# Graph network layers: edge attention, GAT, tensor-product messages and propagation

A Trainium2 kernel in raw Bass, and a series of changes to it. Each change is traced through the code, then its result is given.

The kernel runs in stages, each with its own buffers, semaphores and one instruction stream per engine. `node_tables` walks 26 node tiles in 13 trips of two slots: the vector engine stages a tile, the tensor engine transposes and multiplies it, the scalar engine evacuates the transpose and the hidden product, the vector engine evacuates the rows, and sync stores them. `softmax_edges` and `tensor_edges` walk 104 groups of 512 edges in double-buffered slots, gather rows by index, build one-hot selectors with Abs and Relu, and sum messages per node in PSUM before adding them to `acc`. The softmax keeps a running maximum per destination through two scans, and the scatter stage adds edge weights into the dense matrix `d.A`, which `propagate` multiplies ten times. Inside a stage, ordering between engines comes from explicit semaphore waits; the counts are raised by `then_inc` on the producing instruction or by a separate `sem_inc`.

## The inputs

The reference program's inputs, by name, type and shape:

~~~text
x: float32 [3125, 128]
src: int32 [53125]
dst: int32 [53125]
edge_attr_9: float32 [53125, 9]
edge_weight: float32 [53125]
L0_gnn_W_in: float32 [128, 128]
L0_gnn_b_in: float32 [128]
L0_gnn_Wq: float32 [128, 128]
L0_gnn_bq: float32 [128]
L0_gnn_Wk: float32 [128, 128]
L0_gnn_bk: float32 [128]
L0_gnn_Wv: float32 [128, 128]
L0_gnn_bv: float32 [128]
L2_gnn_W: float32 [128, 128]
L2_gnn_att_src: float32 [4, 32]
L2_gnn_att_dst: float32 [4, 32]
L2_gnn_bias: float32 [128]
L2_gnn_gamma: float32 [128]
L2_gnn_beta: float32 [128]
L3_gnn_w0: float32 [32, 1, 32]
L3_gnn_w1: float32 [32, 1, 32]
L3_gnn_w2: float32 [32, 1, 32]
L3_gnn_w3: float32 [32, 1, 32]
L3_gnn_w4: float32 [32, 1, 32]
~~~

## The kernel

This version passes the check below. Parts that the changes do not touch are left out, as marked.

~~~python
import numpy as np
import concourse.bass as bass
from concourse import mybir
from contextlib import ExitStack
F32 = mybir.dt.float32
I32 = mybir.dt.int32
ALU = mybir.AluOpType
ACT = mybir.ActivationFunctionType
AX = mybir.AxisListType.X
P = 128
N = 3125
E = 53125
D = 128
G = 4
GE = G * P
NG = 2 * -(-E // (2 * GE))
EP = NG * GE
TN = -(-N // P)
NC = TN * P
TW = TN + 1
NP = TW * P
PAD_DST = NC - 1
MASK = 1.0e30
TRASH = NC * NC
EPS = 1.0e-5
STEPS = 10
ALPHA = 0.1
class Stage:
    def __init__(self, nc, name):
        self.nc, self.name, self.stack = nc, name, ExitStack()
    def __enter__(self):
        return self
    def __exit__(self, *error):
        return self.stack.__exit__(*error)
    def sb(self, name, shape, dtype=F32):
        return self.stack.enter_context(self.nc.sbuf_tensor(f"{self.name}_{name}", shape, dtype))
    def ps(self, name, shape):
        size = int(np.prod(shape[1:]))
        bank = self.stack.enter_context(self.nc.psum_tensor(f"{self.name}_{name}", [P, -(-size // 512) * 512], F32))
        dims = " ".join(f"d{k}" for k in range(1, len(shape)))
        sizes = {f"d{k}": shape[k] for k in range(2, len(shape))}
        return bank[0:shape[0], 0:size].rearrange(f"p ({dims}) -> p {dims}", **sizes)
    def sem(self, name):
        return self.stack.enter_context(self.nc.semaphore(f"{self.name}_{name}"))
    def block(self):
        return self.stack.enter_context(self.nc.Block())
def bc(ap, axis, n):
    shape = list(ap.shape)
    return ap.unsqueeze(axis).to_broadcast(shape[:axis] + [n] + shape[axis:])
def prepare(nc, d, c):
    with Stage(nc, "prep") as s:
# ... lines 52 to 65 left out
        def _(sp):
            sp.dma_start(cur[:], d.dst[1:EP + 1].rearrange("(p c) -> p c", p=P)).then_inc(loaded, 16)
            sp.dma_start(prv[:], d.dst[0:EP].rearrange("(p c) -> p c", p=P)).then_inc(loaded, 16)
            sp.dma_start(src[:], d.src.rearrange("(p c) -> p c", p=P)).then_inc(loaded, 16)
            sp.dma_start(c.bases[:], d.bases).then_inc(loaded, 16)
            sp.dma_start(c.x[:], d.x.rearrange("(t p) f -> p t f", p=P)).then_inc(loaded, 16)
            sp.wait_ge(zeroed, 2)
            for t in range(TN):
                rows = d.A[t * P * NC:(t + 1) * P * NC].rearrange("(p r) -> p r", p=P)
                sp.dma_start(rows, zeros[:]).then_inc(stored, 16)
            sp.dma_start(d.A[TRASH:TRASH + P].rearrange("(p r) -> p r", p=P), zeros[:, 0:1]).then_inc(stored, 16)
            sp.dma_start(d.brk[EP:EP + 1].rearrange("(p r) -> p r", p=1), end[:]).then_inc(stored, 16)
            sp.wait_ge(brk_ready, 1)
            sp.dma_start(d.brk[0:EP].rearrange("(p c) -> p c", p=P), brk[:]).then_inc(stored, 16)
            sp.wait_ge(key_ready, 1)
            sp.dma_start(d.key.rearrange("(p c) -> p c", p=P), key[:]).then_inc(stored, 16)
            sp.wait_ge(loaded, 80)
            sp.wait_ge(stored, 16 * (TN + 4))
        @block.gpsimd
        def _(pool):
            nc.gpsimd.memset(c.ident[:], 1.0).then_inc(ones, 1)
            nc.gpsimd.memset(c.lower[:], 1.0).then_inc(ones, 1)
            nc.gpsimd.iota(iota_i[:], pattern=[[1, P]], base=0, channel_multiplier=0).then_inc(iotas, 1)
            nc.gpsimd.iota(pid_i[:], pattern=[[0, 1]], base=0, channel_multiplier=1).then_inc(iotas, 1)
            pool.wait_ge(ones, 2)
            nc.gpsimd.affine_select(out=c.ident[:], in_=c.ident[:], compare_op=ALU.is_equal, fill=0.0,
                                    base=0, pattern=[[-1, P]], channel_multiplier=1).then_inc(made, 1)
            nc.gpsimd.affine_select(out=c.lower[:], in_=c.lower[:], compare_op=ALU.is_gt, fill=0.0,
                                    base=0, pattern=[[-1, P]], channel_multiplier=1).then_inc(made, 1)
            pool.wait_ge(made, 2)
        @block.vector
        def _(dve):
            nc.vector.memset(zeros[:], 0.0).then_inc(zeroed, 1)
            nc.vector.memset(end[:], -MASK).then_inc(zeroed, 1)
            dve.wait_ge(iotas, 2)
            nc.vector.tensor_copy(c.iota[:], iota_i[:]).then_inc(moved, 1)
            nc.vector.tensor_copy(c.pid[:], pid_i[:]).then_inc(moved, 1)
            dve.wait_ge(loaded, 80)
            nc.vector.tensor_tensor(brk[:], prv[:], cur[:], ALU.subtract).then_inc(moved, 1)
            dve.wait_ge(moved, 3)
            nc.vector.tensor_scalar(c.trash[:], c.pid[:], float(TRASH), None, ALU.add).then_inc(moved, 1)
            nc.vector.tensor_scalar(brk[:], brk[:], MASK, None, ALU.mult).then_inc(brk_ready, 1)
            nc.vector.scalar_tensor_tensor(key[:], cur[:], float(NC), src[:], ALU.mult,
                                           ALU.add).then_inc(key_ready, 1)
            dve.wait_ge(moved, 4)
def node_tables(nc, c, s, loads, fix, w_row, stores, hidden=None, b_row=None):
# ... lines 112 to 125 left out
    def _(sp):
        sp.wait_ge(cleared, 1)
        for tile, source in loads:
            sp.dma_start(tile, source).then_inc(loaded, 16)
        with sp.Fori(0, TW // 2) as i:
            for b in range(2):
                sp.wait_ge(rows_ready, i * 2 + (b + 1))
                for table, a, z in stores:
                    sp.dma_start(table[bass.ds((i * 2 + b) * P, P), :], rows[b][:, a:z]).then_inc(stored[b], 16)
        for b in range(2):
            sp.wait_ge(stored[b], 16 * len(stores) * (TW // 2 + 1))
    @block.vector
    def _(dve):
        count = [0]
        def chain(instruction):
            count[0] += 1
            instruction.then_inc(chained, 1)
            dve.wait_ge(chained, count[0])
        fix.clear(chain)
        dve.sem_inc(cleared, 1)
        dve.wait_ge(loaded, 16 * len(loads))
        fix.finish(chain)
        dve.sem_inc(weights, 1)
        for b in range(2):
            dve.sem_inc(stored[b], 16 * len(stores))
        with dve.Fori(0, TW // 2) as i:
            for b in range(2):
                t = i * 2 + b
                dve.wait_ge(transposed, t)
                nc.vector.tensor_copy(xs[b][:], c.x[:, bass.ds(t, 1), :]).then_inc(staged, 1)
                dve.wait_ge(multiplied, t + 1)
                dve.wait_ge(stored[b], (i + 1) * (16 * len(stores)))
                if b_row is None:
                    nc.vector.tensor_copy(rows[b][:], p_rows[b][:]).then_inc(rows_ready, 1)
                else:
                    nc.vector.tensor_tensor(rows[b][:], p_rows[b][:], b_row[:], ALU.add).then_inc(rows_ready, 1)
    @block.scalar
    def _(act):
        act.wait_ge(weights, 1)
        with act.Fori(0, TW // 2) as i:
            for b in range(2):
                act.wait_ge(transposed, i * 2 + (b + 1))
                nc.scalar.copy(xt[b][:], p_xt[b][:]).then_inc(xt_ready, 1)
                if hidden:
                    act.wait_ge(hid, i * 2 + (b + 1))
                    nc.scalar.activation(ht[b][:], p_ht[b][:], ACT.Identity, bias=hidden[1][:]).then_inc(ht_ready, 1)
    @block.tensor
    def _(pe):
        pe.wait_ge(weights, 1)
        with pe.Fori(0, TW // 2) as i:
            for b in range(2):
                t = i * 2 + b
                pe.wait_ge(staged, t + 1)
                nc.tensor.transpose(p_xt[b][:], xs[b][:], c.ident[:]).then_inc(transposed, 1)
                pe.wait_ge(xt_ready, t + 1)
                if hidden:
                    nc.tensor.matmul(p_ht[b][:], hidden[0][:], xt[b][:], start=True, stop=True).then_inc(hid, 1)
                    pe.wait_ge(ht_ready, t + 1)
                nc.tensor.matmul(p_rows[b][:], (ht if hidden else xt)[b][:], w_row[:], start=True,
                                 stop=True).then_inc(multiplied, 1)
class Fix:
    def __init__(self, clear, finish):
        self.clear, self.finish = clear, finish
def attention_tables(nc, d, c):
# ... lines 190 to 197 left out
        def finish(chain):
            chain(nc.vector.tensor_scalar(w_qkv[:, 0:D], w_qkv[:, 0:D], 0.25, None, ALU.mult))
            chain(nc.vector.tensor_scalar(b_qkv[:, 0:D], b_qkv[:, 0:D], 0.25, None, ALU.mult))
        node_tables(nc, c, s, loads, Fix(lambda chain: None, finish), w_qkv,
                    [(d.q_rows, 0, D), (d.kv_rows, D, 3 * D)], (w_in, b_in), b_qkv)
def gat_tables(nc, d, c):
    H, HD = 4, 32
# ... lines 205 to 213 left out
        def clear(chain):
            chain(nc.vector.memset(b0[:], 0.0))
            chain(nc.vector.tensor_copy(heads[:, 0:D], c.ident[:]))
            chain(nc.vector.memset(heads[:, D:], 0.0))
        node_tables(nc, c, s, loads, Fix(clear, lambda chain: None), heads,
                    [(d.xw_rows, 0, D + H), (d.dst_rows, D + H, D + 2 * H)], (w, b0))
U = 32
TPW = D + 7 * U
# ... lines 222 to 233 left out
        def clear(chain):
            chain(nc.vector.memset(w[:], 0.0))
            chain(nc.vector.memset(v2[:], 0.0))
        def finish(chain):
            chain(nc.vector.tensor_scalar(w[:, 0:U], w[:, 0:U], scale[0], None, ALU.mult))
            chain(nc.vector.tensor_scalar(w[:, U:D].rearrange("p (w i) -> p i w", i=3), v2[:], scale[2], None,
                                          ALU.mult))
            chain(nc.vector.tensor_scalar(sU, sU, scale[1], None, ALU.mult))
            for n in range(2):
                chain(nc.vector.tensor_scalar(sV[:, n], sV[:, n], scale[3 + n], None, ALU.mult))
        node_tables(nc, c, s, loads, Fix(clear, finish), w, [(d.tp_rows, 0, TPW)])
def softmax_edges(nc, d, c, name, H, window, table, V0, acc, scatter):
    dots = H == 8
    WD, TD, HD = window.shape[1], table.shape[1], D // H
    with Stage(nc, name) as s:
# ... lines 249 to 263 left out
        decay = s.sb("decay", [H, 1])
        decay_f = s.sb("decay_f", [P, 1])
        less = s.sb("less", [P, G, H])
        prob = s.sb("prob", [P, G, D])
        count = [s.sb(f"count{b}", [P, 2, G]) for b in two]
        msg = s.sb("msg", [P, G, D])
        spread = s.sb("spread", [H, P])
        p_exp = s.ps("p_exp", [P, G, WD])
        p_score = s.ps("p_score", [H, GE])
        p_top = s.ps("p_top", [P, G, H])
        p_decay = s.ps("p_decay", [P, 1])
        p_sum = s.ps("p_sum", [P, G, 2, P])
        if scatter:
            key_row = [s.sb(f"key_row{b}", [P, GE]) for b in two]
            wcol = [s.sb(f"wcol{b}", [P, G]) for b in two]
            key = s.sb("key", [P, G])
            same = s.sb("same", [P, G, P])
            repeats = s.sb("repeats", [P, G])
            first = s.sb("first", [P, G])
            to_f = s.sb("to_f", [P, G])
            to = [s.sb(f"to{b}", [P, G], I32) for b in two]
            add = [s.sb(f"add{b}", [P, G]) for b in two]
            p_add = s.ps("p_add", [P, G])
            same_ready, added, targets, added_up = (
                s.sem(n) for n in ("same_ready", "added", "targets", "added_up"))
        ready = [s.sem(f"ready{b}") for b in two]
        gathered = [s.sem(f"gathered{b}") for b in two]
        (passed, offsets, messages, done, picked, expanded, scored, flipped, topped, lowered, exped, weighed, summed, vec, spread_ready,
         awayed) = (s.sem(n) for n in ("passed", "offsets", "messages", "done", "picked", "expanded", "scored", "flipped", "topped", "lowered",
                                       "exped", "weighed", "summed", "vec", "spread_ready", "awayed"))
        LOADS = (3 + G + (2 if scatter else 0)) * 16
        VEC = 3 + G + (1 if dots else 5) + (G + 4 if scatter else 0)
        pattern = "p t (d h) -> p t d h" if dots else "p t (h d) -> p t h d"
        block = s.block()
        @block.sync
        def _(sp):
            with sp.Fori(0, NG // 2) as i:
                for b in two:
                    g = i * 2 + b
                    sp.wait_ge(done, g + 1)
                    sp.dma_start(cols[b][:], d.cols[bass.ds(g, 1), :, :]).then_inc(ready[b], 16)
                    sp.dma_start(dst_row[b][:], bc(d.dst[bass.ds(g * GE + 1, GE)], 0, P)).then_inc(ready[b], 16)
                    sp.dma_start(brk_row[b][:], bc(d.brk[bass.ds(g * GE, GE + 1)], 0, H)).then_inc(ready[b], 16)
                    if scatter:
                        sp.dma_start(key_row[b][:], bc(d.key[bass.ds(g * GE, GE)], 0, P)).then_inc(ready[b], 16)
                        sp.dma_start(wcol[b][:], d.wcol[bass.ds(g, 1), :, :]).then_inc(ready[b], 16)
                    for t in range(G):
                        base = sp.value_load(c.bases[0:1, bass.ds(g * G + t, 1)], min_val=0, max_val=NC - 1)
                        sp.dma_start(win[b][:, t, :], window[bass.ds(base, P), :]).then_inc(ready[b], 16)
        @block.gpsimd
        def _(pool):
            with pool.Fori(0, NG // 2) as i:
                for b in two:
                    g = i * 2 + b
                    pool.wait_ge(ready[b], (i + 1) * LOADS)
                    pool.sem_inc(passed, 1)
                    for t in range(G):
                        pool.indirect_dma_start(
                            gat[b][:, t, :], None, table,
                            bass.IndirectOffsetOnAxis(ap=cols[b][:, t:t + 1], axis=0)).then_inc(gathered[b], 16)
                    if scatter:
                        pool.wait_ge(targets, (g + 1) * 2)
                        for t in range(G):
                            pool.wait_ge(added_up, (g * G + t) * 16)
                            pool.sem_inc(passed, 1)
                            pool.indirect_dma_start(
                                d.A.rearrange("(n o) -> n o", o=1),
                                bass.IndirectOffsetOnAxis(ap=to[b][:, t:t + 1], axis=0),
                                add[b][:, t:t + 1], None, compute_op=ALU.add).then_inc(added_up, 16)
            if scatter:
                pool.wait_ge(added_up, NG * G * 16)
        @block.scalar
        def _(act):
            with act.Fori(0, NG // 2) as i:
                for b in two:
                    g = i * 2 + b
                    act.wait_ge(offsets, (g + 1) * 2)
                    act.wait_ge(ready[b], (i + 1) * LOADS)
                    for t in range(G):
                        nc.scalar.activation(away[:, 0, t * P:(t + 1) * P], dst_row[b][:, t * P:(t + 1) * P], ACT.Abs,
                                             bias=off[b][:, 1, t:t + 1]).then_inc(awayed, 1)
                        nc.scalar.activation(away[:, 1, t * P:(t + 1) * P], c.iota[:], ACT.Abs,
                                             bias=off[b][:, 0, t:t + 1]).then_inc(awayed, 1)
                    act.wait_ge(awayed, (g + 1) * 2 * G)
                    nc.scalar.activation(pick_t[b][:], away[:, 0, :].rearrange("p (t e) -> p t e", t=G), ACT.Relu,
                                         scale=-1.0, bias=1.0).then_inc(picked, 1)
                    if dots:
                        nc.scalar.activation(pick[b][:], away[:, 1, :].rearrange("p (t e) -> p t e", t=G), ACT.Relu,
                                             scale=-1.0, bias=1.0).then_inc(picked, 1)
                    else:
                        for t in range(G):
                            last = nc.scalar.activation(pick[b][:, t, :], away[:, 1, t * P:(t + 1) * P], ACT.Relu,
                                                        scale=count[b][:, 1, t:t + 1], bias=count[b][:, 0, t:t + 1])
                        last.then_inc(picked, 1)
                    act.wait_ge(picked, (g + 1) * 2)
                    act.wait_ge(topped, g + 1)
                    nc.scalar.activation(decay[:], step_up[:], ACT.Exp, scale=-1.0).then_inc(exped, 1)
                    act.wait_ge(lowered, g + 1)
                    nc.scalar.activation(
                        prob[:].rearrange(pattern, h=H), bc(less[:], 2, HD) if dots else bc(less[:], 3, HD),
                        ACT.Exp).then_inc(exped, 1)
        @block.vector
        def _(dve):
# ... lines 367 to 370 left out
            else:
                view, like = spread[:].rearrange("h (k d) -> h k d", k=H), bc(heads, 2, HD)
            nc.vector.tensor_copy(view, like).then_inc(spread_ready, 1)
            nc.vector.memset(top[1][:], -MASK).then_inc(spread_ready, 1)
            nc.vector.memset(acc[:], 0.0).then_inc(spread_ready, 1)
            dve.wait_ge(spread_ready, 3)
            with dve.Fori(0, NG // 2) as i:
                for b in two:
                    g = i * 2 + b
                    n = [0]
                    def step(instruction, wait=True):
                        n[0] += 1
                        instruction.then_inc(vec, 1)
                        if wait:
                            dve.wait_ge(vec, g * VEC + n[0])
                    src, dst, base, after = (cols[b][:, k * G:(k + 1) * G] for k in range(4))
                    dve.wait_ge(ready[b], (i + 1) * LOADS)
                    if not dots:
                        step(nc.vector.tensor_tensor(count[b][:, 1, :], after, dst, ALU.not_equal))
                        step(nc.vector.tensor_scalar(count[b][:, 0, :], count[b][:, 1, :], 1.0, None, ALU.add))
                        step(nc.vector.tensor_scalar(count[b][:, 1, :], count[b][:, 0, :], -1.0, None, ALU.mult))
                    nc.vector.tensor_tensor(off[b][:, 0, :], base, dst, ALU.subtract).then_inc(offsets, 1)
                    nc.vector.tensor_scalar(off[b][:, 1, :], base, c.pid[:], -1.0, ALU.add,
                                            ALU.mult).then_inc(offsets, 1)
                    dve.wait_ge(gathered[b], (i + 1) * G * 16)
                    if scatter:
# ... lines 397 to 407 left out
                        dve.wait_ge(added, g + 1)
                        nc.vector.tensor_tensor(add[b][:], p_add[:], wcol[b][:], ALU.add).then_inc(targets, 1)
                    dve.wait_ge(expanded, g + 1)
                    if dots:
                        step(nc.vector.tensor_tensor(prod[:], p_exp[:], gat[b][:, :, 0:D], ALU.mult))
                        nc.vector.tensor_reduce(score[b][:], prod[:].rearrange("p t (d h) -> p t h d", h=H), AX,
                                                ALU.add).then_inc(scored, 1)
                    else:
                        step(nc.vector.tensor_tensor(prod[:, :, 0:H], p_exp[:], gat[b][:, :, D:D + H], ALU.add))
                        step(nc.vector.tensor_scalar(prod[:, :, H:2 * H], prod[:, :, 0:H], 0.2, None, ALU.mult))
                        nc.vector.tensor_tensor(score[b][:], prod[:, :, 0:H], prod[:, :, H:2 * H],
                                                ALU.max).then_inc(scored, 1)
                    dve.wait_ge(flipped, g + 1)
                    step(nc.vector.tensor_tensor_scan(run[:], brk_row[b][:, 0:GE], p_score[:],
                                                      top[1 - b][:, GE - 1:GE], ALU.add, ALU.max))
                    step(nc.vector.tensor_tensor_scan(top[b][:, ::-1], brk_row[b][:, GE:0:-1], run[:, ::-1],
                                                      -MASK, ALU.add, ALU.max))
                    nc.vector.tensor_scalar(step_up[:], top[b][:, 0:1], top[1 - b][:, GE - 1:GE], 0.0,
                                            ALU.subtract, ALU.max).then_inc(topped, 1)
                    dve.wait_ge(weighed, 2 * g + 1)
                    nc.vector.tensor_tensor(less[:], score[b][:],
                                            p_top[:],
                                            ALU.subtract).then_inc(lowered, 1)
                    dve.wait_ge(exped, 2 * g + 2)
                    nc.vector.tensor_tensor(msg[:], gat[b][:, :, V0:V0 + D], prob[:], ALU.mult).then_inc(messages, 1)
                    dve.wait_ge(weighed, 2 * g + 2)
                    step(nc.vector.tensor_copy(decay_f[:], p_decay[:]))
                    dve.wait_ge(summed, g + 1)
                    for t in range(G):
                        base = dve.value_load(c.bases[0:1, bass.ds(g * G + t, 1)], min_val=0, max_val=NC - 1)
                        if t == 0:
                            at = acc[:, :, bass.ds(base, 1)]
                            step(nc.vector.tensor_scalar(at, at, decay_f[:], None, ALU.mult))
                        at = acc[:, :, bass.ds(base, P)]
                        instruction = nc.vector.tensor_tensor(at, at, p_sum[:, t, :, :], ALU.add)
                        if t < G - 1:
                            step(instruction)
                        else:
                            instruction.then_inc(done, 1)
                            dve.wait_ge(done, g + 3)
                    assert n[0] == VEC
        @block.tensor
        def _(pe):
            pe.wait_ge(spread_ready, 3)
            with pe.Fori(0, NG // 2) as i:
                for b in two:
                    g = i * 2 + b
                    pe.wait_ge(ready[b], (i + 1) * LOADS)
                    pe.wait_ge(picked, g * 2 + 1)
                    for t in range(G):
                        last = nc.tensor.matmul(p_exp[:, t, :], pick_t[b][:, t, :], win[b][:, t, :],
                                                start=True, stop=True)
                    last.then_inc(expanded, 1)
                    if scatter:
                        pe.wait_ge(same_ready, g + 1)
                        for t in range(G):
                            last = nc.tensor.matmul(p_add[:, t:t + 1], same[:, t, :], wcol[b][:, t:t + 1],
                                                    start=True, stop=True)
                        last.then_inc(added, 1)
                    pe.wait_ge(scored, g + 1)
                    for t in range(G):
                        last = nc.tensor.transpose(p_score[:, t * P:(t + 1) * P], score[b][:, t, :], c.ident[:])
                    last.then_inc(flipped, 1)
                    pe.wait_ge(topped, g + 1)
                    for t in range(G):
                        last = nc.tensor.matmul(p_top[:, t, :], top[b][:, t * P:(t + 1) * P], c.ident[0:H, 0:H],
                                                start=True, stop=True)
                    last.then_inc(weighed, 1)
                    pe.wait_ge(exped, 2 * g + 1)
                    nc.tensor.matmul(p_decay[:], spread[:], decay[:], start=True,
                                     stop=True).then_inc(weighed, 1)
                    pe.wait_ge(picked, g * 2 + 2)
                    pe.wait_ge(messages, g + 1)
                    for t in range(G):
                        nc.tensor.matmul(p_sum[:, t, 0, :], msg[:, t, :], pick[b][:, t, :], start=True, stop=True)
                        last = nc.tensor.matmul(p_sum[:, t, 1, :], prob[:, t, :], pick[b][:, t, :],
                                                start=True, stop=True)
                    last.then_inc(summed, 1)
def finish_layer(nc, d, c, name, divide=None, inner=None, out=None):
    with Stage(nc, name) as s:
# ... lines 488 to 499 left out
        def _(sp):
            if inner:
                for k in range(3):
                    sp.dma_start(rows[:, k, :], bc(inner[k], 0, P)).then_inc(loaded, 16)
            if out is not None:
                sp.wait_ge(ended, 1)
                whole = N // P
                sp.dma_start(out[0:whole * P, :].rearrange("(t p) f -> p t f", p=P),
                             c.x[:, 0:whole, :]).then_inc(stored, 16)
                sp.dma_start(out[whole * P:N, :], c.x[0:N - whole * P, whole, :]).then_inc(stored, 16)
                sp.wait_ge(stored, 32)
        @block.tensor
        def _(pe):
            pe.wait_ge(quotient, 1)
            for q, (a, z) in enumerate(quads):
                for t in range(a, z):
                    last = nc.tensor.transpose(p_t[q][:, t - a, :], c.acc[:, 0, t * P:(t + 1) * P], c.ident[:])
                last.then_inc(flipped, 1)
        @block.scalar
        def _(act):
            var = stats[:, 1, :]
            for k in range(2 if inner else 1):
                act.wait_ge(asked, k + 1)
                nc.scalar.activation(stats[:, 2, :], var, ACT.Sqrt).then_inc(rooted, 1)
        @block.vector
        def _(dve):
            count = [0]
            def chain(instruction):
                count[0] += 1
                instruction.then_inc(chained, 1)
                dve.wait_ge(chained, count[0])
            norms = [0]
            def layernorm():
                mean, var, std = (stats[:, k, :] for k in range(3))
                chain(nc.vector.tensor_reduce(mean, y[:], AX, ALU.add))
                chain(nc.vector.tensor_scalar(mean, mean, 1.0 / D, None, ALU.mult))
                chain(nc.vector.tensor_tensor(y[:], y[:], bc(mean, 2, D), ALU.subtract))
                chain(nc.vector.tensor_tensor(sq[:], y[:], y[:], ALU.mult))
                chain(nc.vector.tensor_reduce(var, sq[:], AX, ALU.add))
                nc.vector.tensor_scalar(var, var, 1.0 / D, EPS, ALU.mult, ALU.add).then_inc(asked, 1)
                norms[0] += 1
                dve.wait_ge(rooted, norms[0])
                chain(nc.vector.reciprocal(std, std))
                chain(nc.vector.tensor_tensor(y[:], y[:], bc(std, 2, D), ALU.mult))
            if divide is not None:
                chain(nc.vector.tensor_scalar(den, den, divide, 1.0e-30, ALU.add, ALU.max))
                chain(nc.vector.reciprocal(den, den))
                chain(nc.vector.tensor_tensor(yt, yt, den, ALU.mult))
            dve.sem_inc(quotient, 1)
            if inner:
                dve.wait_ge(loaded, 48)
            bias, gamma, beta = (bc(rows[:, k, :], 1, TN) for k in range(3))
            for q, (a, z) in enumerate(quads):
                dve.wait_ge(flipped, q + 1)
                other = bias[:, a:z, :] if inner else x[:, a:z, :]
                chain(nc.vector.tensor_tensor(y[:, a:z, :], p_t[q][:, 0:z - a, :], other, ALU.add))
            if inner:
                layernorm()
                chain(nc.vector.tensor_tensor(y[:], y[:], gamma, ALU.mult))
                chain(nc.vector.tensor_tensor(y[:], y[:], beta, ALU.add))
                chain(nc.vector.tensor_tensor(y[:], y[:], x, ALU.add))
            layernorm()
            chain(nc.vector.tensor_copy(x, y[:]))
            dve.sem_inc(ended, 1)
def propagate(nc, d, c):
    RING, KEEP = 4, 5
    CH = 512
    chunks = [(k, min(k + CH, NC)) for k in range(0, NC, CH)]
    assert (TN - KEEP) % RING == 0
    with Stage(nc, "prop") as s:
# ... lines 570 to 584 left out
        A = d.A[0:NC * NC].rearrange("(k p r) -> k p r", k=TN, p=P)
        @block.sync
        def _(sp):
            for k in range(KEEP):
                sp.dma_start(kept[:, k, :], A[k]).then_inc(kept_in, 16)
            for k in range(RING):
                sp.sem_inc(used[k], 1)
            with sp.Fori(0, STEPS) as i:
                for k in range(KEEP, TN):
                    slot, turn = (k - KEEP) % RING, (k - KEEP) // RING
                    sp.wait_ge(used[slot], i * turns + (turn + 1))
                    sp.dma_start(ring[slot][:], A[k]).then_inc(landed[slot], 16)
        @block.tensor
        def _(pe):
            for q, (a, z) in enumerate(quads):
                if q:
                    pe.wait_ge(x01_ready, q)
                for t in range(a, z):
                    last = nc.tensor.transpose(p_t[:, t - a, :], c.x[:, t, :], c.ident[:])
                last.then_inc(x_flipped, 1)
            pe.wait_ge(h_ready, len(quads))
            pe.wait_ge(x01_ready, len(quads))
            pe.wait_ge(kept_in, 16 * KEEP)
            with pe.Fori(0, STEPS) as i:
                for k in range(TN):
                    if k >= KEEP:
                        slot, turn = (k - KEEP) % RING, (k - KEEP) // RING
                        pe.wait_ge(landed[slot], (i * turns + (turn + 1)) * 16)
                    rows = kept[:, k, :] if k < KEEP else ring[slot][:]
                    for n, (a, z) in enumerate(chunks):
                        last = nc.tensor.matmul(p_h[:, a:z], h[:, k, :], rows[:, a:z], start=k == 0,
                                                stop=k == TN - 1)
                        if k == TN - 1:
                            last.then_inc(block_done, 1)
                    if KEEP <= k < TN - 1:
                        last.then_inc(used[slot], 1)
                    elif k == TN - 1:
                        pe.wait_ge(block_done, (i + 1) * len(chunks))
                        pe.sem_inc(used[slot], 1)
                for q, (a, z) in enumerate(quads):
                    pe.wait_ge(evacuated, i * len(chunks) + (z * P + CH - 1) // CH)
                    pe.wait_ge(h_ready, i * len(quads) + len(quads) + q)
                    for t in range(a, z):
                        last = nc.tensor.transpose(p_t[:, t - a, :], ht[:, t * P:(t + 1) * P], c.ident[:])
                    last.then_inc(flipped, 1)
                pe.wait_ge(h_ready, i * len(quads) + 2 * len(quads))
        @block.vector
        def _(dve):
            for q, (a, z) in enumerate(quads):
                dve.wait_ge(x_flipped, q + 1)
                nc.vector.tensor_scalar(x01[:, a * P:z * P], p_t[:, 0:z - a, :].rearrange("p t n -> p (t n)"),
                                        ALPHA, None, ALU.mult).then_inc(x01_ready, 1)
            with dve.Fori(0, STEPS) as i:
                for n, (a, z) in enumerate(chunks):
                    dve.wait_ge(block_done, i * len(chunks) + (n + 1))
                    nc.vector.scalar_tensor_tensor(ht[:, a:z], p_h[:, a:z], 1.0 - ALPHA, x01[:, a:z], ALU.mult,
                                                   ALU.add).then_inc(evacuated, 1)
        @block.scalar
        def _(act):
            for a, z in quads:
                nc.scalar.copy(h[:, a:z, :], c.x[:, a:z, :]).then_inc(h_ready, 1)
            with act.Fori(0, STEPS) as i:
                for q, (a, z) in enumerate(quads):
                    act.wait_ge(flipped, i * len(quads) + (q + 1))
                    nc.scalar.copy(h[:, a:z, :], p_t[:, 0:z - a, :]).then_inc(h_ready, 1)
def tensor_edges(nc, d, c):
    a, b6, c6 = 10 ** -0.5, 30 ** -0.5, 2 * 30 ** -0.5
    with Stage(nc, "tp") as s:
        two = range(2)
        NT = NG * G
        attr = s.sb("attr", [P, NT, 9])
        mat = s.sb("mat", [P, NT, 3, 3])
        cols = [s.sb(f"cols{b}", [P, 4 * G], I32) for b in two]
        gat = [s.sb(f"gat{b}", [P, G, TPW]) for b in two]
        off = [s.sb(f"off{b}", [P, G]) for b in two]
        away = s.sb("away", [P, GE])
        pick = [s.sb(f"pick{b}", [P, G, P]) for b in two]
        msg = [s.sb(f"msg{b}", [P, G, 5, P]) for b in two]
        p_sum = [s.ps(f"p_sum{b}", [P, G, P]) for b in two]
        attr_in, passed, chained, offsets, awayed, picked, messages, summed, done = (
            s.sem(n) for n in ("attr_in", "passed", "chained", "offsets", "awayed", "picked", "messages", "summed",
                               "done"))
        ready = [s.sem(f"ready{b}") for b in two]
        gathered = [s.sem(f"gathered{b}") for b in two]
        block = s.block()
        @block.sync
        def _(sp):
            sp.dma_start(attr[:], d.attr).then_inc(attr_in, 16)
            with sp.Fori(0, NG // 2) as i:
                for b in two:
                    g = i * 2 + b
                    sp.wait_ge(done, (g + 1) * G)
                    sp.dma_start(cols[b][:], d.cols[bass.ds(g, 1), :, :]).then_inc(ready[b], 16)
        @block.gpsimd
        def _(pool):
            with pool.Fori(0, NG // 2) as i:
                for b in two:
                    pool.wait_ge(ready[b], (i + 1) * 16)
                    pool.sem_inc(passed, 1)
                    for t in range(G):
                        pool.indirect_dma_start(
                            gat[b][:, t, :], None, d.tp_rows,
                            bass.IndirectOffsetOnAxis(ap=cols[b][:, t:t + 1], axis=0)).then_inc(gathered[b], 16)
        @block.scalar
        def _(act):
            with act.Fori(0, NG // 2) as i:
                for b in two:
                    g = i * 2 + b
                    act.wait_ge(offsets, g + 1)
                    for t in range(G):
                        nc.scalar.activation(away[:, t * P:(t + 1) * P], c.iota[:], ACT.Abs,
                                             bias=off[b][:, t:t + 1]).then_inc(awayed, 1)
                    act.wait_ge(awayed, (g + 1) * G)
                    nc.scalar.activation(pick[b][:], away[:].rearrange("p (t e) -> p t e", t=G), ACT.Relu,
                                         scale=-1.0, bias=1.0).then_inc(picked, 1)
                    act.wait_ge(picked, g + 1)
        @block.vector
        def _(dve):
            count = [0]
            def chain(instruction):
                count[0] += 1
                instruction.then_inc(chained, 1)
                dve.wait_ge(chained, count[0])
            dve.sem_inc(done, 2 * G)
            chain(nc.vector.memset(c.acc[:, 0, :], 0.0))
            for b in two:
                chain(nc.vector.memset(msg[b][:, :, 4, 0:U], 0.0))
            dve.wait_ge(attr_in, 16)
            y2 = [attr[:, :, 4 + j] for j in range(5)]
            for i, k, j, f in ((0, 1, 1, a), (1, 0, 1, a), (0, 2, 0, a), (2, 0, 0, a), (1, 2, 3, a), (2, 1, 3, a),
                               (1, 1, 2, c6), (0, 0, 2, -b6), (2, 2, 2, -b6)):
                chain(nc.vector.tensor_scalar(mat[:, :, i, k], y2[j], f, None, ALU.mult))
            for i, f in ((0, -a), (2, a)):
                chain(nc.vector.scalar_tensor_tensor(mat[:, :, i, i], y2[4], f, mat[:, :, i, i], ALU.mult, ALU.add))
            with dve.Fori(0, NG // 2) as i:
                for b in two:
                    g = i * 2 + b
                    dve.wait_ge(ready[b], (i + 1) * 16)
                    nc.vector.tensor_tensor(off[b][:], cols[b][:, 2 * G:3 * G], cols[b][:, G:2 * G],
                                            ALU.subtract).then_inc(offsets, 1)
                    dve.wait_ge(gathered[b], (i + 1) * G * 16)
                    y = attr[:, bass.ds(g * G, G), :]
                    m = mat[:, bass.ds(g * G, G), :, :]
                    row, o = gat[b], msg[b]
                    nc.vector.tensor_tensor(o[:, :, 0, :], row[:, :, 0:D], bc(y[:, :, 0], 2, D),
                                            ALU.mult).then_inc(messages, 1)
                    nc.vector.tensor_tensor(o[:, :, 1, U:].rearrange("p t (w k) -> p t w k", k=3),
                                            bc(row[:, :, D:D + U], 3, 3), bc(y[:, :, 1:4], 2, U),
                                            ALU.mult).then_inc(messages, 1)
                    nc.vector.tensor_tensor(o[:, :, 1:4, 0:U],
                                            row[:, :, D + U:D + 4 * U].rearrange("p t (j w) -> p t j w", j=3),
                                            bc(y[:, :, 1:4], 3, U), ALU.mult).then_inc(messages, 1)
                    for j in range(3):
                        v = row[:, :, D + (4 + j) * U:D + (5 + j) * U]
                        nc.vector.tensor_tensor(o[:, :, 2 + j, U:].rearrange("p t (w k) -> p t w k", k=3),
                                                bc(v, 3, 3), bc(m[:, :, j, :], 2, U),
                                                ALU.mult).then_inc(messages, 1)
                for b in two:
                    g = i * 2 + b
                    dve.wait_ge(summed, g + 1)
                    for t in range(G):
                        base = dve.value_load(c.bases[0:1, bass.ds(g * G + t, 1)], min_val=0, max_val=NC - 1)
                        at = c.acc[:, 0, bass.ds(base, P)]
                        nc.vector.tensor_tensor(at, at, p_sum[b][:, t, :], ALU.add).then_inc(done, 1)
                        dve.wait_ge(done, g * G + (2 * G + t + 1))
        @block.tensor
        def _(pe):
            with pe.Fori(0, NG // 2) as i:
                for b in two:
                    g = i * 2 + b
                    pe.wait_ge(picked, g + 1)
                    pe.wait_ge(messages, (g + 1) * 6)
                    for t in range(G):
                        for k in range(5):
                            last = nc.tensor.matmul(p_sum[b][:, t, :], msg[b][:, t, k, :], pick[b][:, t, :],
                                                    start=k == 0, stop=k == 4)
                    last.then_inc(summed, 1)
class Names:
    pass
_IN = ["x", "src", "dst", "bases", "cols", "wcol", "attr", "W_in", "b_in", "Wq", "bq", "Wk", "bk", "Wv", "bv", "W2",
       "att_src", "att_dst", "bias", "gamma", "beta", "w0", "w1", "w2", "w3", "w4"]
def build(nc, args, out, upto=99):
    d, c = Names(), Names()
    for name, ap in args.items():
        d.__dict__[name] = ap
    d.w = [args[f"w{k}"] for k in range(5)]
    def scratch(name, shape):
        return nc.dram_tensor(f"scratch_{name}", shape, F32, kind="Internal").ap()
    d.A = scratch("A", (NC * NC + P,))
    d.brk = scratch("brk", (EP + 1,))
    d.key = scratch("key", (EP,))
    d.q_rows = scratch("q_rows", (NP, D))
    d.kv_rows = scratch("kv_rows", (NP, 2 * D))
    d.xw_rows = scratch("xw_rows", (NP, D + 4))
    d.dst_rows = scratch("dst_rows", (NP, 4))
# ... lines 780 to 812 left out
    def by_group(v):
        return v.reshape(NG, G, P).transpose(0, 2, 1)
# ... lines 815 to 828 left out
def kernel(**inputs):
# ... lines 830 to 833 left out
    args = {k: nc.dram_tensor(f"in_{k}", v.shape, mybir.dt.from_np(v.dtype), kind="ExternalInput").ap()
            for k, v in arrays.items()}
    out = nc.dram_tensor("out", (N, D), F32, kind="ExternalOutput").ap()
# ... lines 837 to 840 left out
~~~

## The check

Each version is built for the chip and then run in the instruction-level simulator with its race detector on. The run must end, and the outputs must be finite and agree with the reference within bounds. A version can fail by a data race (a PSUM bank conflict among them), a semaphore race, a deadlock, NaN or inf, wrong values, a read of memory that it has not written, or a refusal by the build. The simulator fills memory that was never written with NaN and refuses most reads of bytes that still belong to an earlier tile.

## Change 1, to the kernel above

This one passes the check and is taken as given; a later change starts from it.

~~~diff
--- before.py
+++ after.py
@@ -288,8 +288,8 @@
                 s.sem(n) for n in ("same_ready", "added", "targets", "added_up"))
         ready = [s.sem(f"ready{b}") for b in two]
         gathered = [s.sem(f"gathered{b}") for b in two]
-        (passed, offsets, messages, done, picked, expanded, scored, flipped, topped, lowered, exped, weighed, summed, vec, spread_ready,
-         awayed) = (s.sem(n) for n in ("passed", "offsets", "messages", "done", "picked", "expanded", "scored", "flipped", "topped", "lowered",
+        (offsets, messages, done, picked, expanded, scored, flipped, topped, lowered, exped, weighed, summed, vec, spread_ready,
+         awayed) = (s.sem(n) for n in ("offsets", "messages", "done", "picked", "expanded", "scored", "flipped", "topped", "lowered",
                                        "exped", "weighed", "summed", "vec", "spread_ready", "awayed"))
         LOADS = (3 + G + (2 if scatter else 0)) * 16
         VEC = 3 + G + (1 if dots else 5) + (G + 4 if scatter else 0)
@@ -316,7 +316,6 @@
                 for b in two:
                     g = i * 2 + b
                     pool.wait_ge(ready[b], (i + 1) * LOADS)
-                    pool.sem_inc(passed, 1)
                     for t in range(G):
                         pool.indirect_dma_start(
                             gat[b][:, t, :], None, table,
@@ -325,7 +324,6 @@
                         pool.wait_ge(targets, (g + 1) * 2)
                         for t in range(G):
                             pool.wait_ge(added_up, (g * G + t) * 16)
-                            pool.sem_inc(passed, 1)
                             pool.indirect_dma_start(
                                 d.A.rearrange("(n o) -> n o", o=1),
                                 bass.IndirectOffsetOnAxis(ap=to[b][:, t:t + 1], axis=0),
@@ -661,8 +659,8 @@
         pick = [s.sb(f"pick{b}", [P, G, P]) for b in two]
         msg = [s.sb(f"msg{b}", [P, G, 5, P]) for b in two]
         p_sum = [s.ps(f"p_sum{b}", [P, G, P]) for b in two]
-        attr_in, passed, chained, offsets, awayed, picked, messages, summed, done = (
-            s.sem(n) for n in ("attr_in", "passed", "chained", "offsets", "awayed", "picked", "messages", "summed",
+        attr_in, chained, cleared, offsets, awayed, picked, messages, summed, done = (
+            s.sem(n) for n in ("attr_in", "chained", "cleared", "offsets", "awayed", "picked", "messages", "summed",
                                "done"))
         ready = [s.sem(f"ready{b}") for b in two]
         gathered = [s.sem(f"gathered{b}") for b in two]
@@ -680,7 +678,6 @@
             with pool.Fori(0, NG // 2) as i:
                 for b in two:
                     pool.wait_ge(ready[b], (i + 1) * 16)
-                    pool.sem_inc(passed, 1)
                     for t in range(G):
                         pool.indirect_dma_start(
                             gat[b][:, t, :], None, d.tp_rows,
~~~

## Change 2, on top of change 1

~~~diff
--- before.py
+++ after.py
@@ -35,11 +35,7 @@
     def sb(self, name, shape, dtype=F32):
         return self.stack.enter_context(self.nc.sbuf_tensor(f"{self.name}_{name}", shape, dtype))
     def ps(self, name, shape):
-        size = int(np.prod(shape[1:]))
-        bank = self.stack.enter_context(self.nc.psum_tensor(f"{self.name}_{name}", [P, -(-size // 512) * 512], F32))
-        dims = " ".join(f"d{k}" for k in range(1, len(shape)))
-        sizes = {f"d{k}": shape[k] for k in range(2, len(shape))}
-        return bank[0:shape[0], 0:size].rearrange(f"p ({dims}) -> p {dims}", **sizes)
+        return self.stack.enter_context(self.nc.psum_tensor(f"{self.name}_{name}", shape, F32))
     def sem(self, name):
         return self.stack.enter_context(self.nc.semaphore(f"{self.name}_{name}"))
     def block(self):
@@ -468,8 +464,8 @@
                     last.then_inc(flipped, 1)
                     pe.wait_ge(topped, g + 1)
                     for t in range(G):
-                        last = nc.tensor.matmul(p_top[:, t, :], top[b][:, t * P:(t + 1) * P], c.ident[0:H, 0:H],
-                                                start=True, stop=True)
+                        last = nc.tensor.transpose(p_top[:, t, :], top[b][:, t * P:(t + 1) * P],
+                                                   c.ident[0:H, 0:H])
                     last.then_inc(weighed, 1)
                     pe.wait_ge(exped, 2 * g + 1)
                     nc.tensor.matmul(p_decay[:], spread[:], decay[:], start=True,
~~~

The change makes `Stage.ps` allocate each PSUM tensor at its own shape instead of rounding it up to whole banks, and fills `p_top` with `transpose` instead of `matmul`. Two things are to be checked: whether PSUM tensors are placed so that no output crosses a bank and no two engines meet in one, and whether `transpose` with `c.ident[0:H, 0:H]` leaves the same values in `p_top`.

At H = 8, `p_top` holds 32 floats per partition and `p_decay` one. The tensor engine may write `p_decay` while the vector engine reads `p_top` for `less`, so the two need different banks. PSUM tensors that live together get disjoint bank ranges from the allocator, so a tensor of a few bytes still opens its own bank. `p_exp`, `p_score`, `p_top`, `p_decay` and, with `scatter`, `p_add` take one bank each and `p_sum` two, at most seven of eight. Starting on bank edges, the outputs keep inside: 128 floats per piece in `p_score` and `p_sum`, four pieces to a 512-float bank.

The TensorE page of the Trainium skill gives a transpose as `in.T @ identity`. Here `top[b][:, t * P:(t + 1) * P]` is [H, 128] and `c.ident[0:H, 0:H]` is [H, H], so the result is the same [128, H] product that the matmul formed. Operands and output are fp32, each column is written once per group, and nothing accumulates onto it. `last.then_inc(weighed, 1)` still follows the fourth piece, so the waits at `2 * g + 1` keep their meaning.

Verdict: it passes the check.

Result: the version passed the check.

## Change 3, to the kernel above

~~~diff
--- before.py
+++ after.py
@@ -151,7 +151,7 @@
         with dve.Fori(0, TW // 2) as i:
             for b in range(2):
                 t = i * 2 + b
-                dve.wait_ge(transposed, t)
+                dve.wait_ge(transposed, t + 1)
                 nc.vector.tensor_copy(xs[b][:], c.x[:, bass.ds(t, 1), :]).then_inc(staged, 1)
                 dve.wait_ge(multiplied, t + 1)
                 dve.wait_ge(stored[b], (i + 1) * (16 * len(stores)))
@@ -164,7 +164,7 @@
         act.wait_ge(weights, 1)
         with act.Fori(0, TW // 2) as i:
             for b in range(2):
-                act.wait_ge(transposed, i * 2 + (b + 1))
+                act.wait_ge(transposed, i * 2 + (b + 2))
                 nc.scalar.copy(xt[b][:], p_xt[b][:]).then_inc(xt_ready, 1)
                 if hidden:
                     act.wait_ge(hid, i * 2 + (b + 1))
@@ -172,6 +172,7 @@
     @block.tensor
     def _(pe):
         pe.wait_ge(weights, 1)
+        pe.sem_inc(transposed, 1)
         with pe.Fori(0, TW // 2) as i:
             for b in range(2):
                 t = i * 2 + b
@@ -323,15 +324,14 @@
                             bass.IndirectOffsetOnAxis(ap=cols[b][:, t:t + 1], axis=0)).then_inc(gathered[b], 16)
                     if scatter:
                         pool.wait_ge(targets, (g + 1) * 2)
+                        pool.sem_inc(passed, 1)
                         for t in range(G):
-                            pool.wait_ge(added_up, (g * G + t) * 16)
-                            pool.sem_inc(passed, 1)
                             pool.indirect_dma_start(
                                 d.A.rearrange("(n o) -> n o", o=1),
                                 bass.IndirectOffsetOnAxis(ap=to[b][:, t:t + 1], axis=0),
                                 add[b][:, t:t + 1], None, compute_op=ALU.add).then_inc(added_up, 16)
-            if scatter:
-                pool.wait_ge(added_up, NG * G * 16)
+                            pool.wait_ge(added_up, (g * G + (t + 1)) * 16)
+                            pool.sem_inc(passed, 1)
         @block.scalar
         def _(act):
             with act.Fori(0, NG // 2) as i:
~~~

The change adds one to `transposed` before the tensor engine's loop and raises both waits on it by one, and moves the `added_up` wait in `softmax_edges` behind each scatter. Two things are to be checked: whether every wait on `transposed` stands for the same finished transpose as before, and whether each scatter into `d.A` completes before the next one and before the stage ends.

Before its loop the tensor engine passes `pe.wait_ge(weights, 1)`, which the vector engine signals ahead of its own loop, and adds 1 to `transposed`. After that, each transpose adds 1. `dve.wait_ge(transposed, t + 1)` therefore stands for t finished transposes, and the last reader of `xs[b]`, number t - 2, is among them. At t = 0 the initial count alone meets it, so staging starts. `act.wait_ge(transposed, i * 2 + (b + 2))` asks for t + 2, that is t + 1 transposes, so number t has filled `p_xt[b]` before the copy.

Scatter number `g * G + t` adds 16 to `added_up`, and the next Pool line waits for `(g * G + (t + 1)) * 16`, the total with that scatter included. The next scatter sits behind this wait on the same queue, so two never overlap. The last wait has g = 103 and t = 3, giving 416 * 16 = 6656, the sum of all scatters, so Pool leaves the stage with every addition landed. Each wait on `added_up` needs only scatters already issued, so none can block for good.

Verdict: it passes the check.

Result: the version passed the check.

## Change 4, on top of change 3

~~~diff
--- before.py
+++ after.py
@@ -172,7 +172,6 @@
     @block.tensor
     def _(pe):
         pe.wait_ge(weights, 1)
-        pe.sem_inc(transposed, 1)
         with pe.Fori(0, TW // 2) as i:
             for b in range(2):
                 t = i * 2 + b
@@ -324,8 +323,9 @@
                             bass.IndirectOffsetOnAxis(ap=cols[b][:, t:t + 1], axis=0)).then_inc(gathered[b], 16)
                     if scatter:
                         pool.wait_ge(targets, (g + 1) * 2)
-                        pool.sem_inc(passed, 1)
                         for t in range(G):
+                            pool.wait_ge(added_up, (g * G + t) * 16)
+                            pool.sem_inc(passed, 1)
                             pool.indirect_dma_start(
                                 d.A.rearrange("(n o) -> n o", o=1),
                                 bass.IndirectOffsetOnAxis(ap=to[b][:, t:t + 1], axis=0),
~~~

The change removes `pe.sem_inc(transposed, 1)` from before the tensor engine's loop in `node_tables`, and adds a wait on `added_up` and a `passed` increment before each scatter. Two things are to be checked: whether the waits on `transposed` can all be met by the increments that remain, and whether the waits on `added_up` keep the scatters into `d.A` one after another.

In the first turn of `node_tables` the vector engine reaches `dve.wait_ge(transposed, t + 1)` with t = 0 and needs 1. With the increment before the loop gone, only the transpose adds to `transposed`, and it starts at 0. The first transpose waits at `pe.wait_ge(staged, t + 1)` for 1. `staged` rises with the vector engine's `tensor_copy` into `xs[b]`, which stands behind its own wait. Vector waits for the transpose, the transpose waits for vector, and both counts stay at 0.

The scalar engine's `act.wait_ge(transposed, i * 2 + (b + 2))` is a second fault: it needs 2 in turn 0, while the tensor engine needs `xt_ready` at 1 before its second transpose. The first circle is met earlier because not even one transpose runs.

The scatter waits hold in themselves: `(g * G + t) * 16` before a scatter equals the total of its predecessors, and `(g * G + (t + 1)) * 16` after it includes its own 16. The first stage that runs `node_tables` never completes, so the kernel stops there.

Verdict: it deadlocks.

Result: the version deadlocked.

~~~text
DeadlockException: Deadlock detected!
simulate(): machine quiescent with 16 timeline(s) still parked — deadlock:
  Core 0: PE waits for DVE, DVE waits for PE.
  The program has branches, so an instruction said to be still to come may never run.
  Core 0: PE is stuck at I-271 (Matmult, kernel.py:179): qkv_staged (Sem113) is 0 and must be >= 1. DVE I-203 (TensorCopy, kernel.py:155) would add 1, but comes 1 instruction after I-3715, where DVE is stuck; 1 more instruction would add to it.
  Core 0: DVE is stuck at I-3715 (FusedRegOps, just before kernel.py:155): qkv_transposed (Sem114) is 0 and must be >= 1. PE I-271 (Matmult, kernel.py:179) would add 1, but PE is stuck at it; 1 more instruction would add to it.
[cut]
~~~

## Change 5, on top of change 2

~~~diff
--- before.py
+++ after.py
@@ -266,8 +266,7 @@
         spread = s.sb("spread", [H, P])
         p_exp = s.ps("p_exp", [P, G, WD])
         p_score = s.ps("p_score", [H, GE])
-        p_top = s.ps("p_top", [P, G, H])
-        p_decay = s.ps("p_decay", [P, 1])
+        p_top = s.ps("p_top", [P, G * H + 1])
         p_sum = s.ps("p_sum", [P, G, 2, P])
         if scatter:
             key_row = [s.sb(f"key_row{b}", [P, GE]) for b in two]
@@ -420,12 +419,12 @@
                                             ALU.subtract, ALU.max).then_inc(topped, 1)
                     dve.wait_ge(weighed, 2 * g + 1)
                     nc.vector.tensor_tensor(less[:], score[b][:],
-                                            p_top[:],
+                                            p_top[:, 0:G * H].rearrange("p (t h) -> p t h", t=G),
                                             ALU.subtract).then_inc(lowered, 1)
                     dve.wait_ge(exped, 2 * g + 2)
                     nc.vector.tensor_tensor(msg[:], gat[b][:, :, V0:V0 + D], prob[:], ALU.mult).then_inc(messages, 1)
                     dve.wait_ge(weighed, 2 * g + 2)
-                    step(nc.vector.tensor_copy(decay_f[:], p_decay[:]))
+                    step(nc.vector.tensor_copy(decay_f[:], p_top[:, G * H:G * H + 1]))
                     dve.wait_ge(summed, g + 1)
                     for t in range(G):
                         base = dve.value_load(c.bases[0:1, bass.ds(g * G + t, 1)], min_val=0, max_val=NC - 1)
@@ -464,11 +463,11 @@
                     last.then_inc(flipped, 1)
                     pe.wait_ge(topped, g + 1)
                     for t in range(G):
-                        last = nc.tensor.transpose(p_top[:, t, :], top[b][:, t * P:(t + 1) * P],
+                        last = nc.tensor.transpose(p_top[:, t * H:(t + 1) * H], top[b][:, t * P:(t + 1) * P],
                                                    c.ident[0:H, 0:H])
                     last.then_inc(weighed, 1)
                     pe.wait_ge(exped, 2 * g + 1)
-                    nc.tensor.matmul(p_decay[:], spread[:], decay[:], start=True,
+                    nc.tensor.matmul(p_top[:, G * H:G * H + 1], spread[:], decay[:], start=True,
                                      stop=True).then_inc(weighed, 1)
                     pe.wait_ge(picked, g * 2 + 2)
                     pe.wait_ge(messages, g + 1)
~~~

The change removes `p_decay` and puts its single column at the end of `p_top`, in column `G * H`. Two things are to be checked: whether the matmul into that column is ordered against the vector engine's read of `p_top` for `less`, and whether the `start=True` of that matmul leaves the transposed maxima in the other columns intact.

In group g the tensor engine's four transposes into `p_top` bring `weighed` to 2g + 1, and the vector engine reads `p_top[:, 0:G * H]` for `less` after `dve.wait_ge(weighed, 2 * g + 1)`. The tensor engine next waits at `pe.wait_ge(exped, 2 * g + 1)` and writes column `G * H`. That `exped` count comes from the scalar engine's `decay`, which waits for `topped`; the scalar engine's wait on `lowered`, the signal of the `less` read, comes only after it. So the matmul can run before, during or after the read, with no wait from either side. At H = 8, `p_top` is 33 floats, 132 bytes in one 2 KiB bank, and both accesses cover all 128 partitions. The PSUM page of the Trainium skill counts two engines in one bank and quadrant as a collision even on disjoint columns.

The `start=True` of that matmul clears the bank's written bits and not its data, by the same page. The transposed values in columns 0 to 31 are complete and never accumulated onto, so they survive. The unordered write and read of `p_top` remain a race.

Verdict: it fails with a data race.

Result: the version failed with a data race.

~~~text
PsumBankConflict: PSUM bank conflict (core 0): DVE READ(attn_p_top) and the earlier PE WRITE(attn_p_top) both use PSUM bank 2, partitions 0-31, and nothing orders them: the earlier instruction is PE instruction #95 and engine DVE is only synchronized with PE instructions through #94. Two engines may not access one 2048-byte PSUM bank within the same 32-partition quadrant at the same time, reads included and whether or not their bytes overlap (here partitions 0-127 on PE and 0-127 on DVE): the bank is one single-ported RAM per partition and the hardware does not arbitrate. On trn2 the NEFF runs to completion and NRT reports TRAINIUM_NC_ERROR_TYPE_PSUM_COLLISION (NRT_EXEC_COMPLETED_WITH_ERR, code 1004), a colliding read can return corrupted data and a colliding Activation or DVE write is mostly dropped; measured for every pairing of a PE write, an Activation read or write and a DVE read or write in one block, clean across quadrants and across banks. Order the two with a semaphore wait, or put them on different banks. (neuron-cc's scheduler fences such pairs, in a pass concourse does not run; Tile serializes the accesses to each PSUM bank.)
[cut]
~~~

## Change 6, to the kernel above

~~~diff
--- before.py
+++ after.py
@@ -164,7 +164,7 @@
         act.wait_ge(weights, 1)
         with act.Fori(0, TW // 2) as i:
             for b in range(2):
-                act.wait_ge(transposed, i * 2 + (b + 1))
+                act.wait_ge(transposed, i * 2 + (b + 2))
                 nc.scalar.copy(xt[b][:], p_xt[b][:]).then_inc(xt_ready, 1)
                 if hidden:
                     act.wait_ge(hid, i * 2 + (b + 1))
~~~

The change raises the scalar engine's wait on `transposed` in `node_tables` from `i * 2 + (b + 1)` to `i * 2 + (b + 2)`. Two things are to be checked: whether the tensor engine can bring `transposed` to that count before it waits on `xt_ready`, and whether `p_xt[b]` holds the tile that belongs to this turn when it is copied into `xt[b]`.

In the first turn the scalar engine waits at `act.wait_ge(transposed, i * 2 + (b + 2))`, which asks for 2. Only the transposes add to `transposed`, one each. The vector engine passes `dve.wait_ge(transposed, t)` at 0 and stages tile 0; the tensor engine transposes it, and the count becomes 1. The tensor engine then stands at `pe.wait_ge(xt_ready, t + 1)`, needing 1, ahead of its second transpose. `xt_ready` rises only with the scalar engine's copy of `p_xt[0]`, which stands behind the wait for 2. Scalar needs the second transpose, and the tensor engine needs scalar's copy before it issues that transpose. The vector engine joins them at `dve.wait_ge(multiplied, t + 1)`, since no product has been formed.

The contents of `p_xt[b]` are not at fault. Tile t goes to slot t mod 2, and that slot is next written by transpose t + 2. With t + 2 transposes finished, numbers 0 to t + 1, slot b would still hold tile t. That copy is never reached, because `transposed` stays at 1.

Verdict: it deadlocks.

Result: the version deadlocked.

~~~text
DeadlockException: Deadlock detected!
simulate(): machine quiescent with 14 timeline(s) still parked — deadlock:
  Core 0: ACT waits for PE, PE waits for ACT.
  The program has branches, so an instruction said to be still to come may never run.
  Core 0: ACT is stuck at I-245 (TensorCopy, kernel.py:168): qkv_transposed (Sem114) is 1 and must be >= 2. PE I-271 (Matmult, kernel.py:179) adds 1 on each pass of its loop, and PE is stuck in that loop at I-273; 1 more instruction would add to it.
  Core 0: PE is stuck at I-273 (Matmult, kernel.py:182): qkv_xt_ready (Sem115) is 0 and must be >= 1. ACT I-245 (TensorCopy, kernel.py:168) would add 1, but ACT is stuck at it; 1 more instruction would add to it.
[cut]
~~~
